# A change to a kernel

A Trainium2 kernel in raw Bass. Each change is traced through the code before it is run; then its result is given, and at the end why.

## The inputs

From the reference program:

~~~python
kernel_name = 'mk_hybrid_d1_jaxref_r4_739cc8'
~~~

The reference program's inputs, by name, type and shape:

~~~text
L0_attn_a_x: float32 [8, 512, 256]
L0_attn_a_attn_W: float32 [256, 512]
L0_attn_a_attn_b: float32 [512]
L0_attn_a_freq_W: float32 [512, 64]
L0_attn_a_freq_b: float32 [64]
L0_attn_a_out_W: float32 [128, 256]
L0_attn_a_out_b: float32 [256]
L0_attn_a_proj_W: float32 [256, 256]
L0_attn_a_proj_b: float32 [256]
L0_attn_a_identity: float32 [256]
L0_attn_b_Wq: float32 [256, 256]
L0_attn_b_Wk: float32 [256, 256]
L0_attn_b_Wv: float32 [256, 256]
L0_attn_b_Wo: float32 [256, 256]
L0_attn_b_gamma: float32 [16]
L0_attn_b_beta: float32 [16]
L0_ffn_Wg: float32 [256, 1024]
L0_ffn_bg: float32 [1024]
L0_ffn_Wu: float32 [256, 1024]
L0_ffn_bu: float32 [1024]
L0_ffn_Wd: float32 [1024, 256]
L0_ffn_bd: float32 [256]
L0_ffn_Wq: float32 [256, 512]
L0_ffn_keys: float32 [4, 64, 2, 64]
L0_ffn_down_embed: float32 [1024, 256]
L0_ffn_up_embed: float32 [1024, 256]
~~~

## The kernel

This version passes the check below. Parts that the changes do not touch are left out, as marked.

~~~python
from contextlib import ExitStack
import itertools
import math
import concourse.bass as bass
from concourse import mybir
F32 = mybir.dt.float32
F32R = mybir.dt.float32r
BF16 = mybir.dt.bfloat16
U16 = mybir.dt.uint16
I16 = mybir.dt.int16
I32 = mybir.dt.int32
ACT = mybir.ActivationFunctionType
ALU = mybir.AluOpType
AX = mybir.AxisListType
P = 128
B, T, C = 8, 512, 256
KC = C // P
TJ = T // P
NF = 64
SHIFTS = [1 << s for s in range(9)]
TURN = 2.0 * math.pi
SIN_SCALE = 6.2831850
MAGIC = 1.5 * 2.0 ** 23
DCD, NEXP, H, NKEYS, KPH = 1024, 1024, 4, 64, 8
FC = DCD // P
NHI = NEXP // NKEYS
ROWS = 96
LQ = NKEYS // NHI
CANDS = 2 * KPH + 2 * (KPH - 2)
PICKED_ABOVE = 16.3
HEADS, FEAT = 16, 16
HEAD_ROWS = 32
LN_EPS = 1e-5
BIAS = {}
_at = 0
for _name, _n in (("v", C), ("z", C), ("proj", C), ("bd", C), ("f", P), ("gq", P), ("gz", P), ("id", P)):
    BIAS[_name] = (_at, _at + _n)
    _at += _n
NBIAS = _at
# ... lines 40 to 43 left out
class ScanSignals:
    def __init__(self, sem, tag):
        self.all = [sem(f"{tag}_{n}") for n in (
# ... lines 47 to 56 left out
class FfnSignals:
    def __init__(self, sem, tag):
        self.all = [sem(f"{tag}_{n}") for n in (
# ... lines 60 to 68 left out
class AttnSignals:
    def __init__(self, sem, tag):
        self.all = [sem(f"{tag}_{n}") for n in (
# ... lines 72 to 80 left out
def spread(ap, axis, n):
    out = ap.unsqueeze(axis)
    shape = list(out.shape)
    shape[axis] = n
    return out.to_broadcast(shape)
def setup(nc, w, io, sem):
    with ExitStack() as ctx:
        def tmp(name, shape, dt=F32):
            return ctx.enter_context(nc.sbuf_tensor(name, shape, dt))
        bank = [ctx.enter_context(nc.psum_tensor(f"setup_bank{i}", [P, 512], F32)) for i in range(4)]
        scan_loaded, loaded = sem("scan_loaded"), sem("loaded")
        consts_set, signals_open = sem("consts_set"), sem("signals_open")
        ident_ready = sem("ident_ready")
        steps = sem("pool_steps")
        job_done, job_out = sem("job_done"), sem("job_out")
        rows_loaded, upper_made = sem("rows_loaded"), sem("upper_made")
        bias_cleared, bias_moved = sem("bias_cleared"), sem("bias_moved")
        features_cleared = sem("features_cleared")
        outw = tmp("outw", [P, C])
        freqw = tmp("freqw", [P, 4, NF])
        attnw = tmp("attnw", [P, KC, 2 * C])
        outwT = tmp("outwT", [P, KC, P])
        attnqT = tmp("attnqT", [P, KC, C])
        bq_col, bo_col, id_col = tmp("bq_col", [P, KC]), tmp("bo_col", [P, KC]), tmp("id_col", [P, KC])
        ffq = tmp("ffq", [P, KC, H, 2, NKEYS])
        ffqT = tmp("ffqT", [P, H, C])
        keys = tmp("keys_rows", [P, 2, P])
        keysT = tmp("keysT", [P, 2, P])
        de = tmp("de_rows", [P, FC, C])
        wrow = tmp("wrow", [P, 4, 2, C])
        brow = tmp("brow", [1, NBIAS])
        rest = tmp("rest", [1, NBIAS])
        parts = tmp("parts", [1, 3, NBIAS], BF16)
        fq_row = tmp("fq_row", [1, NF])
        bias_rows = [
            (brow[0:1, BIAS["v"][0]:BIAS["v"][1]], io.attn_b[C:2 * C].unsqueeze(0)),
            (brow[0:1, BIAS["z"][0]:BIAS["z"][1]], io.out_b.unsqueeze(0)),
            (brow[0:1, BIAS["proj"][0]:BIAS["proj"][1]], io.proj_b.unsqueeze(0)),
            (brow[0:1, BIAS["bd"][0]:BIAS["bd"][1]], io.bd.unsqueeze(0)),
            (fq_row[:], io.freq_b.unsqueeze(0)),
        ]
        scan_loads = [
            (outw[:], io.out_W), (freqw[:], io.freq_W.rearrange("(k p) n -> p k n", p=P)),
            (attnw[:], io.attn_W.rearrange("(k p) n -> p k n", p=P)),
            (bq_col[:], io.attn_b[0:C].rearrange("(k p) -> p k", p=P)),
            (bo_col[:], io.out_b.rearrange("(k p) -> p k", p=P)),
            (id_col[:], io.identity.rearrange("(k p) -> p k", p=P)),
            (w.wz[:], io.out_W), (w.wproj[:], io.proj_W.rearrange("(k p) n -> p k n", p=P)),
            (w.wv[:], io.attn_W[:, C:2 * C].rearrange("(k p) n -> p k n", p=P)),
        ]
        loads = [
            (keys[:], io.keys.rearrange("(a b) k q n -> (b k) a (q n)", a=2)),
            (de[:], io.down_embed.rearrange("(e p) c -> p e c", p=P)),
        ]
        columns = [(w.bg[:], io.bg.rearrange("(f p) -> p f", p=P)), (w.bu[:], io.bu.rearrange("(f p) -> p f", p=P))]
        for j in range(P // HEAD_ROWS):
            rows = slice(HEAD_ROWS * j, HEAD_ROWS * j + FEAT)
            columns += [(w.gamma[rows], io.gamma.unsqueeze(1)), (w.beta[rows], io.beta.unsqueeze(1))]
        for k in range(KC):
            for q in range(2):
                loads.append((ffq[:, k, :, q, :], io.ffn_Wq[k * P:(k + 1) * P, q * C:(q + 1) * C]
                              .rearrange("p (h n) -> p h n", h=H)))
        for m, src in enumerate((io.b_Wq, io.b_Wk, io.b_Wv, io.b_Wo)):
# ... lines 144 to 195 stand in the diff
        chain = sem("bias_chain")
        with nc.Block() as block:
            @block.sync
            def _(sp):
                for dst, src in bias_rows:
                    sp.dma_start(dst, src).then_inc(rows_loaded, 16)
# ... lines 202 to 217 stand in the diff
                ue = io.up_embed.rearrange("(y a q l) c -> y a l q c", y=2, a=8, q=LQ)
                for y in range(2):
                    for a in range(8):
                        sp.dma_start(w.ue[16 * a:16 * a + 16, y:FC:2, :], ue[y, a]).then_inc(w.ue_loaded, 16)
                for whole, src in ((w.whole_g, io.Wg), (w.whole_u, io.Wu)):
                    sp.dma_start(whole[:], src.rearrange("(k p) n -> p k n", p=P)).then_inc(w.gates_loaded, 16)
            @block.gpsimd
            def _(pool):
                pool.memset(w.gamma[:], 0.0)
                pool.memset(w.beta[:], 0.0).then_inc(features_cleared, 1)
                pool.memset(w.ident[:], 0.0).then_inc(steps, 1)
                pool.memset(w.tri[:], 1.0).then_inc(steps, 1)
                pool.memset(w.bias3[:], 0.0)
                pool.memset(w.freq_bias[:], 0.0).then_inc(bias_cleared, 1)
                pool.memset(w.ones3[:], 1.0)
                pool.memset(w.first_ones[:, 0:T], 1.0)
                pool.memset(w.first_ones[:, T:2 * T], 0.0).then_inc(bias_cleared, 1)
                pool.wait_ge(bias_cleared, 2)
                pool.memset(w.first_ones[0:3, T:2 * T], 1.0)
                pool.memset(w.minus_half[:], -0.5)
                pool.memset(w.eps[:], LN_EPS).then_inc(consts_set, 1)
                pool.memset(w.zeros[:], 0.0)
                pool.memset(w.sel[:], 0.0).then_inc(steps, 1)
                pool.iota(w.iota_lo[:], pattern=[[1, NKEYS], [0, KPH]], base=0, channel_multiplier=0,
                          allow_small_or_imprecise_dtypes=True)
                pool.wait_ge(steps, 1)
                pool.affine_select(out=w.ident[:], in_=w.ident[:], compare_op=ALU.not_equal, fill=1.0, base=0,
                                   pattern=[[-1, P]], channel_multiplier=1).then_inc(ident_ready, 1)
                pool.wait_ge(ident_ready, 1)
                pool.tensor_copy(w.identb[:], w.ident[:])
                pool.wait_ge(steps, 2)
                pool.affine_select(out=w.tri[:], in_=w.tri[:], compare_op=ALU.is_ge, fill=0.0, base=0,
                                   pattern=[[1, P]], channel_multiplier=-1).then_inc(steps, 1)
                for h in range(H):
                    rows = w.sel[32 * h:32 * h + 32]
                    pool.wait_ge(steps, 4 + 2 * h)
                    pool.affine_select(out=rows, in_=rows, compare_op=ALU.not_equal, fill=1.0, base=0,
                                       pattern=[[-8, 2], [-1, 8], [0, NHI]], channel_multiplier=1).then_inc(steps, 1)
                    pool.wait_ge(steps, 5 + 2 * h)
                    pool.affine_select(out=rows, in_=rows, compare_op=ALU.not_equal, fill=1.0, base=-NHI,
                                       pattern=[[0, 2], [0, 8], [-1, NHI]], channel_multiplier=1).then_inc(steps, 1)
                pool.wait_ge(consts_set, 1)
# ... lines 260 to 290 stand in the diff
                act.activation(w.selb[:], w.sel[:], ACT.Copy)
                act.wait_ge(chain, 12)
                act.wait_ge(bias_cleared, 1)
                for g in range(3):
                    act.dma_start(w.bias3[32 * g:32 * g + 3, :], parts[:]).then_inc(bias_moved, 16)
                for row, name in ((0, "f"), (3, "id")):
                    at, end = BIAS[name]
                    act.dma_start(w.freq_bias[row:row + 3, :], parts[0:1, :, at:end]).then_inc(bias_moved, 16)
                for upper, _, whole, made in splits:
                    act.wait_ge(job_out, made)
                    act.activation(upper, whole, ACT.Copy).then_inc(upper_made, 1)
                act.wait_ge(bias_moved, 16 * 5)
            @block.vector
            def _(dve):
                def split_biases(cols, nth):
                    at, b, r = 5 * nth + 2, brow[0:1, cols], rest[0:1, cols]
                    dve.tensor_copy(parts[0:1, 0, cols], b).then_inc(chain, 1)
                    dve.wait_ge(chain, at + 1)
                    dve.tensor_tensor(r, b, parts[0:1, 0, cols], ALU.subtract).then_inc(chain, 1)
                    dve.wait_ge(chain, at + 2)
                    dve.tensor_copy(parts[0:1, 1, cols], r).then_inc(chain, 1)
                    dve.wait_ge(chain, at + 3)
                    dve.tensor_tensor(b, r, parts[0:1, 1, cols], ALU.subtract).then_inc(chain, 1)
                    dve.wait_ge(chain, at + 4)
                    dve.tensor_copy(parts[0:1, 2, cols], b).then_inc(chain, 1)
                f0 = BIAS["f"][0]
                dve.wait_ge(rows_loaded, 16 * len(bias_rows))
                dve.tensor_scalar(brow[0:1, f0:f0 + NF], fq_row[:], 1.0 / TURN, None, ALU.mult).then_inc(chain, 1)
                dve.tensor_scalar(brow[0:1, f0 + NF:f0 + 2 * NF], fq_row[:], 1.0 / TURN, 0.25,
# ... lines 320 to 345 stand in the diff
    parts = spread(w.bias3[rows, a:b], 1, times) if times > 1 else w.bias3[rows, a:b]
    return pe.matmul(out, w.ones3[rows, :], parts, start=True, stop=True)
def nth(i, per_lane, k, lane):
    return i * (2 * per_lane) + 2 * k + lane + 1
def scan_stats(dve, w, r, tiles):
    for l, j in (divmod(tile, TJ) for tile in tiles):
        dve.bn_stats(w.scan_stats[l][:, j, :], w.x[:, bass.ds(r * 2 * TJ + l * TJ + j, 1), :]
                     ).then_inc(w.scan_signals.stats_ready, 1)
def scan_moments(dve, w, r, l):
    S = w.scan_signals
    dve.wait_ge(S.stats_ready, r * (2 * TJ) + (l + 1) * TJ + START)
    dve.memset(w.scan_pause[l][:], 0.0)
    for j in range(TJ):
        dve.bn_aggr(w.scan_mv[l][:, j, :], w.scan_stats[l][:, j, :]).then_inc(S.mv_ready, 1)
def scan_deviations(pool, w, r):
    S, rstd = w.scan_signals, w.scan_rstd
    for l in range(2):
        pool.wait_ge(S.mv_ready, r * (2 * TJ) + (l + 1) * TJ + START)
        pool.wait_ge(S.xn_ready, r * (2 * TJ) + START)
        pool.tensor_tensor(rstd[l][:], w.scan_mv[l][:, :, 1], w.eps[:, 0:TJ], ALU.add).then_inc(S.var_eps, 1)
        pool.wait_ge(S.var_eps, nth(r, 1, 0, l) + START)
        pool.tensor_tensor(rstd[l][:], rstd[l][:], w.minus_half[:, 0:TJ], ALU.pow).then_inc(S.rstd_ready, 1)
def scan_normalise(dve, w, r, tiles=range(2 * TJ)):
    S = w.scan_signals
    for l, j in (divmod(tile, TJ) for tile in tiles):
        if j == 0 or j == tiles[0] % TJ:
            dve.wait_ge(S.rstd_ready, nth(r, 1, 0, l) + START)
        dve.tensor_scalar(w.scan_xn[l][:, j, :], w.x[:, bass.ds(r * 2 * TJ + l * TJ + j, 1), :],
                          w.scan_mv[l][:, j, 0:1], w.scan_rstd[l][:, j:j + 1],
                          ALU.subtract, ALU.mult).then_inc(S.xn_ready, 1)
# ... lines 376 to 382 left out
def ffn_deviations(pool, w, S, r):
# ... lines 384 to 389 left out
    pool.tensor_tensor(w.shift[:], w.mv[:, :, 0], w.rstd[:], ALU.mult).then_inc(S.shift_step, 1)
    pool.wait_ge(S.shift_step, r + 1 + START)
    pool.tensor_tensor(w.shift[:], w.zeros[:, 0:TJ], w.shift[:], ALU.subtract).then_inc(S.shift_ready, 1)
def ffn_normalise(act, w, S, r):
    act.wait_ge(S.shift_ready, r + 1 + START)
    for j in range(TJ):
        act.activation(w.xn[:, j, :], w.x[:, bass.ds(r * TJ + j, 1), :], ACT.Identity,
                       bias=w.shift[:, j:j + 1], scale=w.rstd[:, j:j + 1]).then_inc(S.xn_ready, 1)
# ... lines 398 to 412 left out
def attn_normalise(dve, w, r):
    S = w.attn_signals
    dve.wait_ge(S.rstd_ready, r + 1 + START)
    for j in range(TJ):
        dve.tensor_scalar(w.xn[:, j, :], w.x[:, bass.ds(r * TJ + j, 1), :], w.mv[:, j, 0:1],
                          w.rstd[:, j:j + 1], ALU.subtract, ALU.mult).then_inc(S.xn_ready, 1)
def scan_attention(nc, w, sem):
    with ExitStack() as ctx:
        def tmp(name, shape, dt=F32):
            return [ctx.enter_context(nc.sbuf_tensor(f"{name}{lane}", shape, dt)) for lane in range(2)]
        def psum(name, n):
            return [ctx.enter_context(nc.psum_tensor(f"{name}{lane}", [P, n], F32)) for lane in range(2)]
        zb, gb, fb = psum("zb", 4 * C), psum("gb", 4 * P), psum("fb", T)
        xn = w.scan_xn
        y = tmp("a_y", [P, TJ, C])
        xT = tmp("a_xT", [P, KC, T])
        v = tmp("a_v", [P, TJ, C])
        gs = tmp("a_gs", [P, 2 * TJ, 2, NF])
        whole, turns, wave = tmp("a_whole", [P, T]), tmp("a_turns", [P, T]), tmp("a_wave", [P, T])
        idle = tmp("a_idle", [P, 1])
        peak, scale = tmp("a_peak", [P, TJ]), tmp("a_scale", [P, TJ, 2])
# ... lines 434 to 438 left out
        def twice(g):
            return spread(g[:].rearrange("p (q n) -> p q n", n=NF), 2, 2)
        def halves(i, s, lane, half):
            return i * (4 * (NS + 1)) + 4 * s + 2 * lane + half + 1
        with nc.Block() as block:
            @block.vector
            def _(dve):
                for b in range(2, B):
                    dve.wait_ge(w.x_loaded[b], 16)
                def a_round(i, last):
                    def opening_of_next(s):
# ... lines 450 to 452 left out
                        elif s < 4:
                            scan_stats(dve, w, i + 1, range(2 * s, 2 * s + 2))
                            if s % 2:
                                scan_moments(dve, w, i + 1, s // 2)
                        elif s < NS - 1:
                            scan_normalise(dve, w, i + 1, range(2 * (s - 4), 2 * (s - 3)))
# ... lines 459 to 461 left out
                    for s in range(NS):
                        for l in range(2):
                            dve.wait_ge(S.whole_ready, nth(i, NS, s, l) + START)
                            dve.scalar_tensor_tensor(out=turns[l][:], in0=whole[l][:], scalar=MAGIC, in1=fb[l][:],
                                                     op0=ALU.subtract, op1=ALU.subtract).then_inc(S.turns_ready, 1)
                            if l == 0:
                                opening_of_next(s)
                        for l in range(2):
                            for half in range(2):
                                tiles = slice(half * TJ // 2, (half + 1) * TJ // 2)
                                dve.wait_ge(S.z_psum, halves(i, s + 1, l, half) + START)
                                dve.tensor_reduce(peak[l][:, tiles], zb[l][:].rearrange("p (j c) -> p j c", c=C)[:, tiles],
# ... lines 474 to 477 left out
                            dve.reciprocal(scale[l][:], spread(peak[l][:], 2, 2)).then_inc(S.scale_ready, 1)
                            dve.wait_ge(S.scale_ready, nth(i, NS, s, l) + START)
                            if s < NS - 1:
                                dve.wait_ge(S.g_psum, nth(i, NS, s + 1, l) + START)
                                by = spread(scale[l][:].rearrange("p j q -> p (j q)"), 2, NF)
                                if l == 0:
                                    dve.tensor_tensor(gs[l][:, :, 0, :], gb[l][:].rearrange("p (q n) -> p q n", n=NF), by,
                                                      ALU.mult).then_inc(S.gs_ready, 1)
                                else:
                                    dve.tensor_tensor(gs[l][:], twice(gb[l]), spread(by, 2, 2), ALU.mult
                                                      ).then_inc(S.gs_ready, 1)
                            else:
                                dve.wait_ge(S.v_ready, nth(i, 1, 0, l) + START)
                                for j in range(TJ):
                                    dve.scalar_tensor_tensor(out=y[l][:, j, :], in0=zb[l][:, j * C:(j + 1) * C],
                                                             scalar=scale[l][:, j, 0:1], in1=v[l][:, j, :],
                                                             op0=ALU.mult, op1=ALU.mult).then_inc(S.y_ready, 1)
# ... lines 495 to 501 left out
            @block.gpsimd
            def _(pool):
                def split_gates():
                    pool.wait_ge(w.gates_loaded, 16 * 2)
                    for n, (split, whole) in enumerate(((w.wg, w.whole_g), (w.wu, w.whole_u))):
                        pool.tensor_copy(split[:, 0], whole[:]).then_inc(w.gates_split, 1)
                        pool.wait_ge(w.gates_split, 2 * n + 1)
                        pool.tensor_tensor(split[:, 1], whole[:], split[:, 0].bitcast(F32), ALU.subtract
# ... lines 510 to 515 left out
            @block.tensor
            def _(pe):
                def turn_x(i, l):
                    pe.wait_ge(S.xn_ready, i * (2 * TJ) + (l + 1) * TJ + START)
                    for k, out in enumerate((fb[l], gb[l])):
                        for j in range(TJ):
                            mm = pe.transpose(out[:, j * P:(j + 1) * P], xn[l][:, j, k * P:(k + 1) * P], w.ident[:])
                    mm.then_inc(S.xT_psum, 1)
                def turn_y(i, l):
                    pe.wait_ge(S.y_ready, i * (2 * TJ) + (l + 1) * TJ + START)
                    for k in range(KC):
                        for j in range(TJ):
                            mm = pe.transpose(zb[l][:, k * T + j * P:k * T + (j + 1) * P],
                                              y[l][:, j, k * P:(k + 1) * P], w.ident[:])
# ... lines 530 to 535 left out
                def products(out, n, lhsT, rhs, each_half=None):
                    for j in range(TJ):
                        for k, a in enumerate(lhsT):
                            mm = pe.matmul(out[:, j * n:(j + 1) * n], a[:, j * P:(j + 1) * P], rhs[k],
                                           start=False, stop=k == len(lhsT) - 1, skip_group_check=True)
                        if each_half is not None and j % (TJ // 2) == TJ // 2 - 1:
                            mm.then_inc(each_half, 1)
                    return mm
                def rows(l):
                    return [xT[l][:, k, :] for k in range(KC)]
                def a_round(i, last):
                    def start_f(l, n):
                        pe.matmul(fb[l][:], w.freq_bias[:], w.first_ones[:, T - n:2 * T - n], start=True, stop=True)
                    def features(s, l):
# ... lines 550 to 556 left out
                        for j in range(TJ):
                            width = min(P, T - j * P - n)
                            if width > 0:
                                prev = gs[l][:, 2 * j].rearrange("p d n -> p (d n)")
                                pe.matmul(fb[l][:, j * P + n:j * P + n + width], prev, w.ident[:, 0:width],
                                          start=False, stop=False, is_transpose=width == P, skip_group_check=True)
                        for j in range(TJ):
                            own = gs[l][:, 2 * j + 1].rearrange("p d n -> p (d n)")
                            mm = pe.matmul(fb[l][:, j * P:(j + 1) * P], own, w.ident[:],
                                           start=False, stop=True, is_transpose=True, skip_group_check=True)
                        mm.then_inc(S.f_psum, 1)
                    def states(s, l):
                        pe.wait_ge(S.wave_ready, nth(i, NS, s, l) + START)
                        products(zb[l], C, [wave[l]], [w.wz[:]], S.z_psum)
                        if s < NS - 1:
                            if s > 0 and l == 1:
                                pe.wait_ge(S.g1_begun, i * (NS - 2) + s + START)
                            products(gb[l], P, [wave[l]], [w.gz[:]]).then_inc(S.g_psum, 1)
                    def values(l):
                        token_bias(l, "v")
                        products(zb[l], C, rows(l), [w.wv[:, k, :] for k in range(KC)], S.z_psum)
                    for l in range(2):
                        pe.wait_ge(S.xT_ready, nth(i, 2, 0, l) + START)
                        gain_bias(l, "gq")
                        products(gb[l], P, rows(l), [w.gq[:, k, :] for k in range(KC)]).then_inc(S.g_psum, 1)
# ... lines 582 to 587 left out
                    for l in range(2):
                        pe.wait_ge(S.v_ready, nth(i, 1, 0, l) + START)
                        token_bias(l, "z")
                        gain_bias(l, "gz")
                        states(0, l)
                    for s in range(1, NS):
                        features(s, 0)
                        token_bias(0, "z")
                        if s < NS - 1:
                            gain_bias(0, "gz")
# ... lines 598 to 607 left out
                    for l in range(2):
# ... lines 609 to 612 left out
                        products(zb[l], C, rows(l), [w.wproj[:, k, :] for k in range(KC)]).then_inc(S.proj_psum, 1)
                pe.matmul(zb[0][:, 0:2], w.freq_bias[:], w.first_ones[:, T - 1:T + 1], start=True, stop=True)
                add_bias(pe, w, zb[1][:, 0:P], "gz", 2).then_inc(S.cols_psum, 1)
# ... lines 616 to 620 left out
            @block.scalar
            def _(act):
# ... lines 623 to 626 left out
                def a_round(i, last):
# ... lines 628 to 631 left out
                    for s in range(NS):
                        for l in range(2):
                            act.wait_ge(S.f_psum, nth(i, NS, s, l) + START)
                            act.activation(whole[l][:], fb[l][:], ACT.Copy, bias=MAGIC).then_inc(S.whole_ready, 1)
# ... lines 636 to 640 left out
                            act.activation(wave[l][:], turns[l][:], ACT.Sin, scale=-SIN_SCALE).then_inc(S.wave_ready, 1)
# ... lines 642 to 672 left out
def experts_ffn(nc, w, io, sem, tag):
    with ExitStack() as ctx:
        def tmp(name, shape, dt=F32):
            return ctx.enter_context(nc.sbuf_tensor(f"{tag}_{name}", shape, dt))
        def psum(name, n):
            return ctx.enter_context(nc.psum_tensor(f"{tag}_{name}", [P, n], F32))
        G = TJ * H
        UNITS = 2 * FC
# ... lines 681 to 683 left out
        two, acc = [psum(f"two{n}", 1024) for n in range(3)], psum("acc", TJ * C)
        xn = w.xn
        hot_x = xn[:].rearrange("p j c -> p (j c)").bitcast(BF16).rearrange("p (g r i) -> p g r i", g=G, i=KPH)
        E = tmp("E", [P, 2, H, T])
# ... lines 688 to 690 left out
        reach = tmp("reach", [P, FC, T])
        hT = tmp("hT", [P, 2, KC, T], F32R)
        sim_row = tmp("sim", [P, TJ * 512])
        sim = sim_row[:].rearrange("p (t q h k) -> p t q h k", q=2, h=H, k=NKEYS)
        scoreT, digitsT = tmp("scoreT", [P, LQ, T]), tmp("digitsT", [P, LQ, T], BF16)
# ... lines 696 to 699 left out
        pairs = [gate[:], mid[:, 2:4, :]]
# ... lines 701 to 725 left out
        after = order.index(("R", 2 * TURN_X_IN + 1)) + 1
# ... lines 727 to 736 left out
        with nc.Block() as block:
            @block.sync
            def _(sp):
                if tag == "f2":
                    for b in range(B):
                        sp.wait_ge(S.x_added, b + 1 + START)
                        sp.dma_start(io.out[b].rearrange("(j p) c -> p j c", p=P),
                                     w.x[:, b * TJ:(b + 1) * TJ, :]).then_inc(w.out_stored, 16)
                    sp.wait_ge(w.out_stored, 16 * B)
            @block.vector
            def _(dve):
# ... lines 748 to 753 left out
                def add_x(r):
                    dve.wait_ge(S.mix_used, r * FC + FC + START)
                    xs = w.x[:, bass.ds(r * TJ, TJ), :].rearrange("p j c -> p (j c)")
                    dve.tensor_tensor(xs, acc[:], xs, ALU.add).then_inc(S.x_added, 1)
                def a_round(i, turns, first, last):
# ... lines 759 to 806 left out
                    def gated(f):
                        dve.wait_ge(*turns.act_has_read(i, ("g", f)))
                        dve.scalar_tensor_tensor(out=gated_at[f], in0=wide(turns, ("g", f))[:, T:2 * T],
                                                 scalar=w.bu[:, f:f + 1], in1=gate[:, f % 2, :],
                                                 op0=ALU.add, op1=ALU.mult).then_inc(S.dve_read, 1)
# ... lines 812 to 825 left out
                    dve.tensor_tensor(below, top, top[:, :, :, 0:1].to_broadcast([P, 2, G, KPH]),
                                      ALU.subtract).then_inc(S.below_ready, 1)
# ... lines 828 to 866 left out
                    link("rows", dve.tensor_tensor(row_sum, row_sum, expo[:, 0], ALU.mult))
# ... lines 868 to 879 left out
                    link("two", dve.tensor_tensor(hot_x[:, :, :, 0:2], hot_x[:, :, :, 0:2], hot_x[:, :, :, 2:4], ALU.add))
# ... lines 881 to 887 left out
                    dve.tensor_copy(of_all[:, 1:LQ], spread(of_all[:, 0], 1, LQ - 1)).then_inc(S.digits_ready, 1)
# ... lines 889 to 913 left out
                    def mix(c):
                        both = pairs[c % 2]
                        dve.wait_ge(S.heads_added, i * FC + c + 1 + START)
                        dve.tensor_tensor(both[:, 0, :], both[:, 0, :], both[:, 1, :], ALU.add).then_inc(S.mix_step, 1)
                        if c >= 2:
                            dve.wait_ge(S.mix_used, i * FC + c - 1 + START)
                        else:
                            dve.wait_ge(S.mid_used, i * FC + c + 1 + START)
                        dve.wait_ge(S.mix_step, i * FC + c + 1 + START)
                        dve.tensor_tensor(mixed[c % 2], both[:, 0, :], reach[:, c, :], ALU.mult).then_inc(S.mix_ready, 1)
                    def add_heads(c):
                        dve.wait_ge(*turns.dve_has_read(i, ("R", 2 * c + 1)))
                        if c == 1:
                            dve.wait_ge(S.mid_used, i * FC + 4 + START)
                        dve.tensor_tensor(pairs[c % 2], E[:, c % 2, 0:2], E[:, c % 2, 2:4], ALU.add
                                          ).then_inc(S.heads_added, 1)
                    for u in range(UNITS):
# ... lines 931 to 934 left out
                        dve.scalar_tensor_tensor(out=two_heads, in0=wide(turns, ("R", u))[:], scalar=PICKED_ABOVE,
                                                 in1=two_heads, op0=ALU.is_gt, op1=ALU.mult).then_inc(S.dve_read, 1)
# ... lines 937 to 960 left out
            def _(pool):
# ... lines 962 to 971 left out
            def _(pe):
# ... lines 973 to 998 left out
                def a_round(i, turns, last):
# ... lines 1000 to 1045 left out
                    for q in range(LQ):
# ... lines 1047 to 1052 left out
                        for t in range(TJ):
                            at = q % 2 * T + t * P
# ... lines 1055 to 1057 left out
                    def experts(c):
                        pe.wait_ge(S.mix_ready, i * FC + c + 1 + START)
# ... lines 1060 to 1063 left out
                    def fill(name, stationary, moving):
# ... lines 1065 to 1067 left out
                        for h in (u % 2 * 2, u % 2 * 2 + 1):
                            rows = slice(32 * h, 32 * h + 32)
# ... lines 1070 to 1109 left out
            def _(act):
# ... lines 1111 to 1133 left out
                def a_round(i, turns, last):
                    act.wait_ge(S.mix_ready, i * FC + START)
# ... lines 1136 to 1156 left out
                    act.activation(ln_total[:], total[:], ACT.Ln, scale=1.0 / 2048).then_inc(S.ln_ready, 1)
# ... lines 1158 to 1166 left out
                    for u in range(UNITS):
                        c, p = u // 2, u % 2
                        act.wait_ge(*turns.filled(i, ("S", u)))
                        if c >= 2 and p == 0:
                            act.wait_ge(S.heads_added, i * FC + c - 1 + START)
# ... lines 1172 to 1184 left out
class Turns:
    def __init__(self, order, readers, before, each, S):
        self.order, self.reader = order, readers
        self.before, self.each = before, each
# ... lines 1189 to 1206 left out
    def _read_to(self, i, at):
# ... lines 1208 to 1210 left out
        for engine, signal in (("act", self.S.act_read), ("dve", self.S.dve_read)):
            if reader in (engine, "both"):
                extra = (self._count(self.order[:at + 1], engine) if at >= 0
                         else -self._count(past[len(past) + at + 1:], engine))
                waits.append((signal, i * self._count(self.each, engine) + self._count(self.before, engine)
                              + extra + START))
        return waits
    def free(self, i, name):
        at = self.order.index(name) - 3
        return [] if at < 0 and not self.before else self._read_to(i, at)
def linear_attention(nc, w, sem):
    with ExitStack() as ctx:
        def tmp(name, shape, dt=F32):
            return ctx.enter_context(nc.sbuf_tensor(f"b_{name}", shape, dt))
        def psum(name, n):
            return ctx.enter_context(nc.psum_tensor(f"b_{name}", [P, n], F32))
# ... lines 1227 to 1234 left out
        two = [psum(f"two{n}", 1024) for n in range(3)]
# ... lines 1236 to 1252 left out
        turned, v = [("t", t) for t in range(TJ)], [("v", n) for n in range(2)]
# ... lines 1254 to 1268 left out
        with nc.Block() as block:
            @block.vector
            def _(dve):
# ... lines 1272 to 1275 left out
                def head_deviations(r, p):
                    v, y, z = (x[:, p * 2 * NG:(p + 1) * 2 * NG] for x in (var, rms, step))
                    at = r * 10 + 5 * p + START
# ... lines 1279 to 1281 left out
                    dve.wait_ge(S.rms_step, at + 2)
                    dve.tensor_tensor(z, y, y, ALU.mult).then_inc(S.rms_step, 1)
                    dve.wait_ge(S.rms_step, at + 3)
                    dve.scalar_tensor_tensor(out=z, in0=z, scalar=-0.5, in1=v, op0=ALU.mult, op1=ALU.mult
                                             ).then_inc(S.rms_step, 1)
                    dve.wait_ge(S.rms_step, at + 4)
                    dve.scalar_tensor_tensor(out=y, in0=z, scalar=1.5, in1=y, op0=ALU.add, op1=ALU.mult
                                             ).then_inc(S.rms_step, 1)
                    dve.wait_ge(S.rms_step, at + 5)
# ... lines 1291 to 1350 left out
                rows = w.wqk[:].rearrange("p k (g f) -> p k g f", f=FEAT)
                dve.tensor_reduce(mean[:], rows, AX.X, ALU.add).then_inc(centred, 1)
                dve.wait_ge(centred, 1)
                dve.scalar_tensor_tensor(out=rows, in0=spread(mean[:], 3, FEAT), scalar=-1.0 / FEAT, in1=rows,
                                         op0=ALU.mult, op1=ALU.add).then_inc(centred, 1)
# ... lines 1356 to 1371 left out
            def _(pool):
# ... lines 1373 to 1378 left out
            def _(pe):
# ... lines 1380 to 1411 left out
                def scores(i, turns, u, side):
# ... lines 1413 to 1416 left out
                    for b, (kb, at) in enumerate(BLOCKS[k]):
                        for q, out in enumerate(outs):
                            for j in range(2):
                                rows = slice(HEAD_ROWS * (2 * q + j), HEAD_ROWS * (2 * q + j + 1))
# ... lines 1421 to 1511 left out
            def _(act):
# ... lines 1513 to 1522 left out
                def turned_features(i, turns, t, side):
                    act.wait_ge(*turns.filled(i, turned[t]))
                    act.activation(qkT[side][:, :, t * P:(t + 1) * P],
                                   wide(turns, turned[t])[:].rearrange("p (n c) -> p n c", c=P), ACT.Identity,
                                   bias=w.beta[:], scale=w.gamma[:]).then_inc(S.act_read, 1)
# ... lines 1528 to 1569 left out
def program(nc, io, phases=("a", "f1", "b", "f2")):
    with ExitStack() as ctx:
        def sb(name, shape, dt=F32):
            return ctx.enter_context(nc.sbuf_tensor(name, shape, dt))
        def sem(name):
            return ctx.enter_context(nc.semaphore(name))
        w = Named()
        w.x = sb("x", [P, B * TJ, C])
        w.ident, w.identb, w.tri = sb("ident", [P, P]), sb("identb", [P, P], BF16), sb("tri", [P, P])
# ... lines 1579 to 1584 left out
        w.deT, w.wsim = sb("deT", [P, 2, KC, NEXP], F32R), sb("wsim", [P, 2, KC, 2 * H * NKEYS], F32R)
        w.wg, w.wu = sb("wg", [P, 2, KC, DCD], F32R), sb("wu", [P, 2, KC, DCD], F32R)
        w.bg, w.bu = sb("bg", [P, FC]), sb("bu", [P, FC])
        w.wqk, w.wvb, w.wo = sb("wqk", [P, KC, 2 * C]), sb("wvb", [P, KC, C]), sb("wo", [P, KC, C])
# ... lines 1589 to 1595 left out
        w.x_loaded = [sem(f"x_loaded{b}") for b in range(B)]
        w.ue_loaded, w.gates_loaded, w.gates_split = sem("ue_loaded"), sem("gates_loaded"), sem("gates_split")
        w.out_stored = sem("out_stored")
        with ExitStack() as scan_ctx:
            def scan_sb(name, shape):
                return scan_ctx.enter_context(nc.sbuf_tensor(name, shape, F32))
# ... lines 1602 to 1621 left out
     io.Wd, io.bd, io.ffn_Wq, io.keys, io.down_embed, io.up_embed) = args
# ... lines 1623 to 1652 left out
def kernel(**inputs):
# ... lines 1654 to 1658 left out
    for name in _INPUTS:
        a = _np.ascontiguousarray(inputs[name])
        arrays[f"in_{name}"] = a
        args.append(nc.dram_tensor(f"in_{name}", a.shape, mybir.dt.from_np(a.dtype), kind="ExternalInput").ap())
# ... lines 1663 to 1665 left out
~~~

## The check

Each version is built for the chip and then run in the instruction-level simulator with its race detector on. The run must end, and the outputs must be finite and agree with the reference within bounds. A version can fail by a data race, a semaphore race, a deadlock, NaN or inf, wrong values, a read of memory that it has not written, or a refusal by the build. The simulator fills memory that was never written with NaN and refuses most reads of bytes that still belong to an earlier tile. The race detector takes semaphore waits and drains, with what follows from them, as order. Queue order serves between TensorE's matmuls and transposes, except in the row-tile case below; on another engine it does not order a compute instruction's write after an earlier compute instruction's read, whatever the distance. It also counts as data races, when nothing orders them, two engines on one PSUM bank and 32-partition quadrant, reads included; two matmuls from different row tiles of one tiling mode into one bank and quadrant; and two Pool instructions in which different Q7 cores both read or both write the same 16 partitions, the cores being counted from each operand's start partition. A wait on an engine's compute instruction covers its earlier compute instructions. Most reads of SBUF or PSUM bytes last written under another tensor's name are refused, padding included.

## Change 1, to the kernel above

~~~diff
--- before.py
+++ after.py
@@ -144,52 +144,54 @@
             loads.append((wrow[:, m], src.rearrange("(r p) c -> p r c", p=P)))
         deT, wsim = tmp("deT32", [P, KC, NEXP]), w.xn[:].rearrange("p (k a) c -> p k (a c)", k=KC)
         jobs = []
-        def turned(src, dst):
-            jobs.append(([(src, None)], P, dst, 1.0))
+        def turned(srcs, dst):
+            jobs.append(([[(src, None)] for src in srcs], P, dst, 1.0))
+        def product(pairs, m, dst, scale):
+            jobs.append(([pairs], m, dst, scale))
         for k in range(KC):
-            turned(outw[:, k * P:(k + 1) * P], outwT[:, k, :])
-            for r in range(KC):
-                turned(attnw[:, r, k * P:(k + 1) * P], attnqT[:, k, r * P:(r + 1) * P])
+            cols = slice(k * P, (k + 1) * P)
+            turned([outw[:, cols]], outwT[:, k, :])
+            turned([attnw[:, r, cols] for r in range(KC)], attnqT[:, k, :])
         for half in range(2):
             fw = [freqw[:, 2 * half + k, :] for k in range(KC)]
             cols = slice(half * NF, (half + 1) * NF)
-            jobs.append(([(outwT[:, k, :], fw[k]) for k in range(KC)], P, w.gz[:, cols], 1.0 / TURN))
+            product([(outwT[:, k, :], fw[k]) for k in range(KC)], P, w.gz[:, cols], 1.0 / TURN)
             for r in range(KC):
-                jobs.append(([(attnqT[:, k, r * P:(r + 1) * P], fw[k]) for k in range(KC)],
-                             P, w.gq[:, r, cols], 1.0 / TURN))
+                product([(attnqT[:, k, r * P:(r + 1) * P], fw[k]) for k in range(KC)], P, w.gq[:, r, cols], 1.0 / TURN)
             for name, col in (("gz", bo_col), ("gq", bq_col)):
                 at = BIAS[name][0] + half * NF
-                jobs.append(([(col[:, k:k + 1], fw[k]) for k in range(KC)], 1, brow[0:1, at:at + NF], 1.0 / TURN))
+                product([(col[:, k:k + 1], fw[k]) for k in range(KC)], 1, brow[0:1, at:at + NF], 1.0 / TURN)
             if half == 0:
                 for d in range(2):
                     at = BIAS["id"][0] + d * NF
-                    jobs.append(([(id_col[:, k:k + 1], fw[k]) for k in range(KC)], 1,
-                                 brow[0:1, at:at + NF], 1.0 / TURN))
+                    product([(id_col[:, k:k + 1], fw[k]) for k in range(KC)], 1, brow[0:1, at:at + NF], 1.0 / TURN)
         scan_jobs = len(jobs)
+        turned([keys[:, k, :] for k in range(KC)], keysT[:])
         for k in range(KC):
-            turned(keys[:, k, :], keysT[:, k, :])
-            for h in range(H):
-                turned(ffq[:, k, h].rearrange("p q n -> p (q n)"), ffqT[:, h, k * P:(k + 1) * P])
-        for q in range(2):
-            for h in range(H):
+            turned([ffq[:, k, h].rearrange("p q n -> p (q n)") for h in range(H)], ffqT[:, :, k * P:(k + 1) * P])
+        for k in range(KC):
+            pieces = []
+            for q in range(2):
                 rows = slice(q * NKEYS, (q + 1) * NKEYS)
-                for k in range(KC):
-                    jobs.append(([(ffqT[rows, h, k * P:(k + 1) * P],
-                                   keysT[rows, h // 2, (h % 2) * NKEYS:(h % 2 + 1) * NKEYS])],
-                                 P, wsim[:, k, (q * H + h) * NKEYS:(q * H + h + 1) * NKEYS], 1.0))
+                for h in range(H):
+                    pieces.append([(ffqT[rows, h, k * P:(k + 1) * P],
+                                    keysT[rows, h // 2, (h % 2) * NKEYS:(h % 2 + 1) * NKEYS])])
+            jobs.append((pieces, P, wsim[:, k, :], 1.0))
         wsim_made = len(jobs)
         deT_made = []
         for k in range(KC):
-            for e in range(FC):
-                block = deT[:, k].rearrange("p (q i l) -> p i q l", q=LQ, l=NHI)[:, 2 * e:2 * e + 2]
-                turned(de[:, e, k * P:(k + 1) * P], block)
+            for e in range(0, FC, 4):
+                block = deT[:, k].rearrange("p (q i l) -> p i q l", q=LQ, l=NHI)[:, 2 * e:2 * e + 8]
+                turned([de[:, e + n, k * P:(k + 1) * P] for n in range(4)], block)
             deT_made.append(len(jobs))
         for k in range(KC):
-            for r in range(2):
-                turned(wrow[:, 0, r, k * P:(k + 1) * P], w.wqk[:, k, r * P:(r + 1) * P])
-                turned(wrow[:, 1, r, k * P:(k + 1) * P], w.wqk[:, k, C + r * P:C + (r + 1) * P])
-                turned(wrow[:, 2, r, k * P:(k + 1) * P], w.wvb[:, k, r * P:(r + 1) * P])
-                turned(wrow[:, 3, r, k * P:(k + 1) * P], w.wo[:, k, r * P:(r + 1) * P])
+            cols = slice(k * P, (k + 1) * P)
+            turned([wrow[:, m, r, cols] for m in range(2) for r in range(2)], w.wqk[:, k, :])
+            turned([wrow[:, 2, r, cols] for r in range(2)], w.wvb[:, k, :])
+            turned([wrow[:, 3, r, cols] for r in range(2)], w.wo[:, k, :])
+        def job_bank(n, pieces, m):
+            width = P if pieces[0][0][1] is None else pieces[0][0][1].shape[-1]
+            return bank[n % 4][0:m, 0:width * len(pieces)], width
         splits = [(w.wsim[:, 0], w.wsim[:, 1], wsim, wsim_made)]
         for k in range(KC):
             splits.append((w.deT[:, 0, k], w.deT[:, 1, k], deT[:, k], deT_made[k]))
@@ -202,16 +204,17 @@
                 def load_x(b):
                     sp.dma_start(w.x[:, b * TJ:(b + 1) * TJ, :],
                                  io.x[b].rearrange("(j p) c -> p j c", p=P)).then_inc(w.x_loaded[b], 16)
+                for dst, src in scan_loads:
+                    sp.dma_start(dst, src, allow_slow_non_contiguous=True).then_inc(scan_loaded, 16)
                 load_x(0)
                 load_x(1)
-                for dst, src in scan_loads:
-                    sp.dma_start(dst, src, allow_slow_non_contiguous=True).then_inc(scan_loaded, 16)
                 for signal in w.all_signals:
                     sp.sem_inc(signal, START)
                 sp.sem_inc(signals_open, 1)
                 sp.wait_ge(features_cleared, 1)
                 for dst, src in columns:
                     sp.dma_start(dst, src, allow_slow_non_contiguous=True).then_inc(loaded, 16)
+                sp.wait_ge(loaded, 16 * (len(loads) + len(columns)))
                 for b in range(2, B):
                     load_x(b)
                 sp.dma_start(w.wd[:], io.Wd.rearrange("(f p) n -> p f n", p=P)).then_inc(w.ue_loaded, 16)
@@ -260,31 +263,35 @@
                 pool.wait_ge(steps, 4 + 2 * H)
                 pool.wait_ge(signals_open, 1)
                 scan_deviations(pool, w, 0)
-                for n, (upper, lower, whole, _) in enumerate(splits):
+                for n, (upper, lower, whole, _) in enumerate(splits[:2]):
                     pool.wait_ge(upper_made, n + 1)
                     pool.tensor_tensor(lower, whole, upper.bitcast(F32), ALU.subtract)
             @block.tensor
             def _(pe):
                 pe.wait_ge(scan_loaded, 16 * len(scan_loads))
                 pe.wait_ge(ident_ready, 1)
-                for n, (products, m, dst, scale) in enumerate(jobs):
+                for n, (pieces, m, dst, scale) in enumerate(jobs):
                     if n == scan_jobs:
                         pe.wait_ge(loaded, 16 * (len(loads) + len(columns)))
                     if n >= 4:
                         pe.wait_ge(job_out, n - 3)
-                    width = products[0][1].shape[-1] if products[0][1] is not None else P
-                    out = bank[n % 4][0:m, 0:width]
-                    if products[0][1] is None:
-                        pe.transpose(out, products[0][0], w.ident[:]).then_inc(job_done, 1)
+                    out, width = job_bank(n, pieces, m)
+                    if pieces[0][0][1] is None:
+                        for c, [(src, _)] in enumerate(pieces):
+                            mm = pe.transpose(out[:, c * P:(c + 1) * P], src, w.ident[:])
+                        mm.then_inc(job_done, 1)
                         turned_last = n
                         continue
                     if n == turned_last + 1:
                         pe.wait_ge(job_out, n)
-                    for k, (lhsT, rhs) in enumerate(products):
-                        mm = pe.matmul(out, lhsT, rhs, start=(k == 0), stop=(k == len(products) - 1))
+                    for c, products in enumerate(pieces):
+                        for k, (lhsT, rhs) in enumerate(products):
+                            mm = pe.matmul(out[:, c * width:(c + 1) * width], lhsT, rhs,
+                                           start=(k == 0), stop=(k == len(products) - 1))
                     mm.then_inc(job_done, 1)
             @block.scalar
             def _(act):
+                act.wait_ge(scan_loaded, 16 * len(scan_loads))
                 for dst, src in loads:
                     act.dma_start(dst, src, allow_slow_non_contiguous=True).then_inc(loaded, 16)
                 act.wait_ge(steps, 4 + 2 * H)
@@ -320,26 +327,37 @@
                                   ALU.mult, ALU.add).then_inc(chain, 1)
                 dve.wait_ge(chain, 2)
                 split_biases(slice(0, NGIVEN), 0)
-                dve.wait_ge(signals_open, 1)
-                for b in range(2):
-                    dve.wait_ge(w.x_loaded[b], 16)
-                scan_stats(dve, w, 0, range(2 * TJ))
-                for l in range(2):
-                    scan_moments(dve, w, 0, l)
-                for n, (products, m, dst, scale) in enumerate(jobs):
+                for n, (pieces, m, dst, scale) in enumerate(jobs):
+                    if n == 6:
+                        dve.wait_ge(signals_open, 1)
+                        dve.wait_ge(w.x_loaded[0], 16)
+                        scan_stats(dve, w, 0, range(0, TJ))
+                    if n == 7:
+                        scan_moments(dve, w, 0, 0)
+                    if n == 8:
+                        dve.wait_ge(w.x_loaded[1], 16)
+                        scan_stats(dve, w, 0, range(TJ, 2 * TJ))
+                    if n == 9:
+                        scan_moments(dve, w, 0, 1)
                     if n == scan_jobs:
                         dve.wait_ge(job_out, n)
                         split_biases(slice(NGIVEN, NBIAS), 1)
-                        scan_normalise(dve, w, 0)
-                    width = products[0][1].shape[-1] if products[0][1] is not None else P
+                    out, _ = job_bank(n, pieces, m)
                     dve.wait_ge(job_done, n + 1)
-                    src = bank[n % 4][0:m, 0:width]
                     if len(dst.shape) == 4:
-                        src = src.rearrange("p (i q l) -> p i q l", q=LQ, l=NHI)
+                        out = out.rearrange("p (i q l) -> p i q l", q=LQ, l=NHI)
+                    elif len(dst.shape) == 3:
+                        out = out.rearrange("p (a b) -> p a b", a=dst.shape[1])
                     if scale == 1.0:
-                        dve.tensor_copy(dst, src).then_inc(job_out, 1)
+                        dve.tensor_copy(dst, out).then_inc(job_out, 1)
                     else:
-                        dve.tensor_scalar(dst, src, scale, None, ALU.mult).then_inc(job_out, 1)
+                        dve.tensor_scalar(dst, out, scale, None, ALU.mult).then_inc(job_out, 1)
+                    if n in (scan_jobs + 4, scan_jobs + 6):
+                        at = (n - scan_jobs - 4) // 2 * TJ
+                        scan_normalise(dve, w, 0, range(at, at + TJ))
+                upper, lower, whole, _ = splits[2]
+                dve.wait_ge(upper_made, 3)
+                dve.tensor_tensor(lower, whole, upper.bitcast(F32), ALU.subtract)
 def add_bias(pe, w, out, name, g, times=1):
     a, b = BIAS[name]
     rows = slice(32 * g, 32 * g + 32)
~~~

### Trace

1. The diff in order.
- Job list: a job becomes a list of `pieces`, each a product list. Several transposes, or the 8 products of one `wsim` row block, now share one PSUM bank. `job_bank` gives the bank slice.
- sync: `scan_loads` go ahead of `load_x(0)`; a wait on `loaded` stands before `load_x(2..7)`.
- gpsimd: only `splits[:2]`.
- tensor: loops over pieces into column slices, one `job_done` per job.
- scalar: waits on `scan_loaded` before issuing `loads`.
- vector: statistics at jobs 6 to 9, normalise after `scan_jobs + 4` and `+ 6`, 3-D destinations, third split at the end.

2. Job numbers. k=0 gives jobs 0 (outw) and 1 (attnw); k=1 gives 2 and 3. Half 0: gz 4, gq 5 and 6, bias rows 7 and 8, id 9 and 10. Half 1: 11, 12, 13, 14, 15. So `scan_jobs` = 16. Then keys 16, ffq 17 and 18, wsim 19 and 20, `wsim_made` = 21. deT: 21, 22 (made 23), 23, 24 (made 25). The wrow jobs are 25 to 30, 31 jobs in all.

3. Widths. Job 0: 1 × 128 columns. Job 1: 256 into `attnqT[:, k, :]`, [P, 256]. Job 16: 256, viewed as [P, 2, 128] for `keysT[:]`. Job 17: 4 × 128 = 512 into `ffqT[:, :, 0:128]`, [P, 4, 128]. Job 19: width 64 × 8 = 512 into `wsim[:, 0, :]`, where `w.xn` gives (a c) = 2 × 256 = 512. Job 21: 512 as (i q l) = 8 × 4 × 16, against `[:, 0:8]` of 16. Job 22 takes 8:16. Job 25: 512 into `wqk`, in the order m, r, which gives columns m·256 + r·128, as before. Every output stays within 512 fp32, one bank.

4. Does bank reuse hold? Bank n % 4, and `pe.wait_ge(job_out, n - 3)` before job n: job 20 (bank 0) waits for `job_out` 17, that is job 16 read. The vector engine increments `job_out` once per job on the evacuation itself. PE increments on the last instruction of the job, and the Trainium skill's TensorE page states that matmuls complete in program order. So `job_done` n+1 covers the pieces, and the PE-against-vector side closes.

5. Do products read finished transposes? `if n == turned_last + 1: pe.wait_ge(job_out, n)`: job 4 waits for 4, job 19 for 19, with job 18 evacuated. `keysT` and `ffqT` are complete. Job 20 follows job 19 on the queue. Closed.

6. The pieces of job 19. The list is q outer, h inner: `rows = slice(q * NKEYS, (q + 1) * NKEYS)`. Pieces 0 to 3 take `ffqT[0:64, h, 0:128]` and `keysT[0:64, ...]`, columns 0:256. Pieces 4 to 7 take partitions 64:128 of both, columns 256:512. Output is `bank[3][0:128, c*64:(c+1)*64]`, all four quadrants. K is 64, so the first four start at row 0 of the array and the last four at row 64: two row tiles of one 64-row mode.

7. Does anything order piece 3 against piece 4? The inner loops are
`for c, products in enumerate(pieces):` / `mm = pe.matmul(out[:, c * width:(c + 1) * width], lhsT, rhs, ...)`
with no wait between trips; the only increment is `mm.then_inc(job_done, 1)` after piece 7. The PE queue is the sole order. Queue order serves TensorE pairs except across row tiles, and these are such a pair. The Trainium skill's PSUM page says different row tiles may not access one bank at the same time, that software must synchronise them, and that two such writes into one bank and quadrant raise the collision error. Disjoint columns do not help, since the bank and quadrant are shared.

8. Was this closed before? In the old list every (q, h, k) was its own job with bank `n % 4`; two q values met in one bank only through jobs at least 4 apart, with `job_out` between them. The old order placed neighbouring jobs of different q in different banks. The merge removes that separation. Job 20 repeats it in bank 0.

9. Other merged jobs: transposes use all 128 rows, one row position, queue order serves. Products of jobs 4 to 15 have K = 128. Each `start=True` in job 19 clears bits only, and each piece is a single product, so values would not be lost by the flags.

10. Sync order: could `sp.wait_ge(loaded, ...)` hang? `columns` are issued by sp before it; `loads` come from scalar once `scan_loaded` reaches its full count, which sp issued first. `features_cleared` comes from the first gpsimd memsets. No cycle.

11. Vector against gpsimd: `scan_normalise` after job 20 waits for `rstd_ready` of lane 0. gpsimd makes it in `scan_deviations` from `mv_ready`, given after `scan_moments` at jobs 7 and 9; gpsimd reaches it before its split loop. `signals_open` is awaited at job 6, before the first scan signal is incremented by vector. No cycle.

12. Second `split_biases` at n = 16 follows `job_out` 16, so the brow pieces of jobs 7 to 10, 14 and 15 are written. Scalar's `chain` 12 comes from it and does not depend on a later job.

13. Third split: `dve.wait_ge(upper_made, 3)`; scalar makes upper 3 after `job_out` 25. The vector engine writes `deT[:, 1]` in jobs 23 and 24, ahead of that increment, and the wait covers them. Upper and lower are different slices of `w.deT`. Closed.

14. Weighing: every place but one closes. Jobs 19 and 20 put products of row tiles 0 and 64 into one bank and the same quadrants with only queue order between them. The access stands on every schedule, and the detector needs no actual overlap to report an unordered pair. The forecast is a data race on PSUM, between piece 3 and piece 4 of job 19.

Verdict before the run: it fails with a data race (chance of passing: 6 in 100).

### Result

The version failed with a data race.

~~~text
PsumBankConflict: PSUM bank conflict (core 0): PE WRITE(setup_bank3) and the earlier PE WRITE(setup_bank3) both use PSUM bank 3, partitions 0-31, and nothing orders them: the earlier instruction is PE instruction #44 and engine PE is only synchronized with PE instructions through #40. PSUM collision: two Tensor Engine matmuls from different row tiles (stationary operands at SBUF partitions 0 and 64, tiling mode 64x128) write the same PSUM bank quadrant (partitions 0-127 and 0-127) without ordering. The PE array runs different row tiles of one tiling mode concurrently; on trn2 this is NRT error 1004 (PSUM_COLLISION) at 4 or more fp32 columns per matmul and silently wrong sums at 1-2 columns.
Prior Instruction I-347 :  PE Matmult out=[dt.float32@setup_bank3_set+192:[[512, 128], [1, 64]]] in=[dt.float32@keysT_set+192:[[256, 64], [1, 64]], dt.float32@ffqT_set+768:[[1024, 64], [1, 128]]] start_tensor_calc=True stop_tensor_calc=True tile_size=(64, 128) tile_position=(0, 0) 
Current Instruction I-348 :  PE Matmult out=[dt.float32@setup_bank3_set+256:[[512, 128], [1, 64]]] in=[dt.float32@keysT_set+16384:[[256, 64], [1, 64]], dt.float32@ffqT_set+65536:[[1024, 64], [1, 128]]] start_tensor_calc=True stop_tensor_calc=True tile_size=(64, 128) tile_position=(64, 0) 
~~~

## Trying a fix

Steps 6 and 7 found it: I-347 at `setup_bank3` +192 is piece 3 of job 19, row tile 0, PE #44; I-348 at +256 is piece 4, row tile 64. PE is synchronized only through #40. Each bank must hold one q between evacuations; job 20 needs it too.

~~~diff
--- before.py
+++ after.py
@@ -171,11 +171,11 @@
             turned([ffq[:, k, h].rearrange("p q n -> p (q n)") for h in range(H)], ffqT[:, :, k * P:(k + 1) * P])
         for k in range(KC):
-            pieces = []
             for q in range(2):
+                pieces = []
                 rows = slice(q * NKEYS, (q + 1) * NKEYS)
                 for h in range(H):
                     pieces.append([(ffqT[rows, h, k * P:(k + 1) * P],
                                     keysT[rows, h // 2, (h % 2) * NKEYS:(h % 2 + 1) * NKEYS])])
-            jobs.append((pieces, P, wsim[:, k, :], 1.0))
+                jobs.append((pieces, P, wsim[:, k, q * H * NKEYS:(q + 1) * H * NKEYS], 1.0))
         wsim_made = len(jobs)
         deT_made = []
~~~

Jobs 19 to 22 each hold four products of one row tile, 256 columns, in banks 3, 0, 1 and 2. A bank returns only after `job_out` covers its evacuation. `wsim_made` becomes 23 and `deT_made` 25 and 27, both computed from the list, so the split waits follow. `scan_normalise` now comes after jobs 20 and 22, with no cycle. The remaining risk is a fault in the moved loads or statistics that the early stop hid. Chance of passing: 88 in 100.

The patched version passed the check.

The pass confirms the fault and shows the moved loads, statistics and splits clean in the simulator; the patched version was not run on a chip. The patch cures: each bank holds one row tile until `job_out`. It keeps most of the `wsim` merge: four jobs of 256 columns, where change 1 made two of 512 out of sixteen of 64. "Each bank must hold one q" is too strong, since a wait between the two groups would also serve.

## Why change 1 failed

The deciding rule is in the PSUM page of the Trainium skill and in the message: different row tiles of one tiling mode may not write one bank and quadrant unsynchronised, even at disjoint columns. Before the change, each `wsim` product was its own job, with neighbouring jobs in different banks and `job_out` between two uses of one bank. A chip would meet the fault too: at 64 fp32 columns, the page and the message give error 1004.

The trace in hindsight. Steps 6 to 8 decided it, and they hold.

The same pattern in job 20, named in step 8, was not run because the check stopped at job 19; the patched version lacks it, since no job there mixes `q` values. That pass settles, for the simulator only, the questions that steps 10 to 13 take up about the sync order, the scan statistics, the bias split and the third split: the patch leaves those lines unchanged, though the jobs after `wsim` are numbered two higher.

To carry over. When separate matmul jobs are merged into one PSUM bank, list the start partition of each stationary operand: pieces of one tiling mode that start in different row tiles and write the same 32-partition quadrant of the bank need a wait or an explicit drain between them, or different banks, even at disjoint columns.
